# Feature matmuls of an even slab and the opening of the next odd slab re-cut over PE row groups, with fields, weights and semaphores to match

A Trainium2 kernel in raw Bass, reviewed for correctness before it was run.

## The reference

~~~python
import numpy as np
import jax
import jax.numpy as jnp
def _softmax(x, axis=-1):
    return jax.nn.softmax(x, axis=axis)
def _gelu(x):
    return jax.nn.gelu(x, approximate=True)
def _silu(x):
    return jax.nn.silu(x)
def _sigmoid(x):
    return jax.nn.sigmoid(x)
def _layernorm(x, axis=-1, eps=1e-05):
    m = jnp.mean(x, axis=axis, keepdims=True)
    v = jnp.var(x, axis=axis, keepdims=True)
    return (x - m) / jnp.sqrt(v + eps)
def _scatter_add(tgt, idx, src, axis=0):
    return tgt.at[idx].add(src)
def _segment_sum(src, seg, n):
    return jax.ops.segment_sum(src, seg, n)
kernel_name = 'mk_rec_standalone_d1_rec_r8_ae1014'
def setup_inputs(seed: int=0):
    np.random.seed(seed)
    _w = jnp.asarray
    def _rec_inputs():
        import jax
        import jax.numpy as jnp
        _rk = jax.random.key(seed)
        r_x0 = -0.000520686 + 1.00062 * jax.random.normal(jax.random.fold_in(_rk, 1), (2048, 32, 32), jnp.float32)
        return r_x0
    r_x0 = _rec_inputs()
    def _L0_rec_setup():
        import jax, jax.numpy as jnp
        import numpy as np
        B, M, D = (256, 32, 32)
        H1, H2 = (128, 64)
        def _cin_layer(x0, x, kernel):
            m = x0.shape[1]
            h_prev = x.shape[1]
            W = kernel.reshape(m, h_prev, kernel.shape[1])
            return jnp.einsum('bmd,bhd,mho->bod', x0, x, W)
        key = jax.random.key(seed)
        ks = jax.random.split(key, 5)
        x0 = jax.random.normal(ks[0], (B, M, D), dtype=jnp.float32)
        k1 = jax.random.normal(ks[1], (M * M, M), dtype=jnp.float32) * 0.05
        k2 = jax.random.normal(ks[2], (M * M, H1), dtype=jnp.float32) * 0.05
        k3 = jax.random.normal(ks[3], (M * H1, H2), dtype=jnp.float32) * 0.05
        kf = jax.random.normal(ks[4], (M + H1 + H2, 1), dtype=jnp.float32) * 0.05
        return {'x0': x0, 'k1': k1, 'k2': k2, 'k3': k3, 'kf': kf}
    _L0_rec_all = _L0_rec_setup()
    _L0_rec_in = {k: v for k, v in _L0_rec_all.items() if k in ('k1', 'k2', 'k3', 'kf')}
    del _L0_rec_all
    return {'r_x0': r_x0, 'L0_rec_k1': _L0_rec_in['k1'], 'L0_rec_k2': _L0_rec_in['k2'], 'L0_rec_k3': _L0_rec_in['k3'], 'L0_rec_kf': _L0_rec_in['kf']}
def reference(r_x0, L0_rec_k1, L0_rec_k2, L0_rec_k3, L0_rec_kf):
    import jax
    import jax.numpy as jnp
    def _L0_rec_ref(x0, k1, k2, k3, kf):
        import jax, jax.numpy as jnp
        import numpy as np
        B, M, D = (256, 32, 32)
        H1, H2 = (128, 64)
        def _cin_layer(x0, x, kernel):
            m = x0.shape[1]
            h_prev = x.shape[1]
            W = kernel.reshape(m, h_prev, kernel.shape[1])
            return jnp.einsum('bmd,bhd,mho->bod', x0, x, W)
        x = x0
        finals = []
        for k in (k1, k2, k3):
            x = _cin_layer(x0, x, k)
            finals.append(jnp.sum(x, axis=-1))
        finals = jnp.concatenate(finals, axis=-1)
        logit = finals @ kf
        return logit
    y = _L0_rec_ref(r_x0, L0_rec_k1, L0_rec_k2, L0_rec_k3, L0_rec_kf)
    return y
_drawn_inputs = setup_inputs
def setup_inputs(seed=0):
    import zlib
    import numpy as np
    out = dict(_drawn_inputs(seed))
    spreads = {}
    factors = {}
    for name, (base, spread) in spreads.items():
        noise = np.random.default_rng([zlib.crc32(name.encode()), seed]).standard_normal(out[name].shape)
        drawn = base * np.exp(spread * noise) if base else spread * noise
        out[name] = jnp.asarray(drawn.astype(out[name].dtype))
    for name, factor in factors.items():
        out[name] = (out[name] * factor).astype(out[name].dtype)
    return out
~~~

## The kernel before

This version passed the check below.

~~~python
from contextlib import ExitStack
import numpy as np
import concourse.bass as bass
from concourse import mybir
F32 = mybir.dt.float32
BF16 = mybir.dt.bfloat16
ALU = mybir.AluOpType
ACT = mybir.ActivationFunctionType
AX = mybir.AxisListType
B, M, D = 2048, 32, 32
H1, H2 = 128, 64
G = M
Q = 4
P = Q * M
CHUNK = 512
CHUNKS = 4
SLAB = CHUNKS * CHUNK
SLABS = B * D // SLAB
PAIR = SLAB // 2
BCH = CHUNK // D
WRAP = 2 * M - 1
NBUF = 4
PARTS = 3
K3_PARTS = 2
ZERO, A, B_, C = (0, 0), (9, 2), (6, 6), (7, 8)
UV, UW, VW, WW = range(4)
TILES = 4
FIRST = {UV: (ZERO, A), UW: (ZERO, B_), VW: (A, C), WW: (B_, C)}
SECOND = {UW: (ZERO, C), VW: (A, B_)}
HALFWAY = slice((Q - 1) * M, P)
ORDERS = (FIRST, {t: pair[::-1] for t, pair in FIRST.items()})
FEATS = slice(0, (Q - 1) * M)
KZ, KF2, KF1, PICK, FOLD = (slice(*ends) for ends in (
    (0, 4 * M), (4 * M, 4 * M + 1), (4 * M + 1, 4 * M + 2), (4 * M + 2, 8 * M + 2), (8 * M + 2, 9 * M + 2)))
def index(pair, q, i):
    return tuple((i + first + step * q) % M for first, step in pair)
def rows_of_tables():
    orders = [[index(FIRST[t], q, i) for q in range(Q) for i in range(M)] for t in range(TILES)]
    rows = [[a * M + c for a, c in o] for o in orders] + [[c * M + a for a, c in o] for o in orders]
    return np.array(rows + [[(p % M) * (M + 1) for p in range(P)]])
def selections():
    pick = np.zeros((M, Q, M), np.float32)
    fold = np.zeros((Q, M, M), np.float32)
    home, fix = {}, np.zeros((P, 2, 2, P), np.float32)
    for q in range(Q):
        for i in range(M):
            for m in index((B_, C), q, i):
                pick[m, q, i] += 1
                fold[q, i, m] -= 1
            for n, t in enumerate((UV, WW)):
                home[frozenset(index(FIRST[t], q, i))] = (n, q * M + i)
    for source, t in enumerate((UW, VW)):
        for q in range(Q):
            for i in range(M):
                n, row = home[frozenset(index(SECOND[t], q, i))]
                fix[q * M + i, n, source, row] += (1, 0.5)[n]
    return (np.tile(pick.reshape(M, P), (CHUNKS, 1)),
            fix.reshape(P, 4 * P), fold.reshape(P, M))
def small(kf, pick, fold):
    kz = np.zeros((P, FOLD.stop), np.float32)
    kz[0:H2, M] = kz[H2:, M + 1] = kf[M + H1:, 0]
    kz[:, 2 * M:KZ.stop] = np.tile(np.eye(M, dtype=np.float32), (Q, 2))
    kz[:, KF2] = kf[M:M + H1]
    kz[:, KF1] = np.tile(kf[0:M], (Q, 1))
    kz[:, PICK] = pick
    kz[:, FOLD] = fold
    return kz
def wait(engine, semaphore, value):
    if not isinstance(value, int) or value > 0:
        engine.wait_ge(semaphore, value)
def cin_kernel(nc, u_rows, v_rows, x_chunks, k1g, k2t, k3p, kz, fixes, out):
    with ExitStack() as ctx:
        def sb(name, shape, dt=F32):
            return ctx.enter_context(nc.sbuf_tensor(name, shape, dt))
        def pb(name, shape):
            return ctx.enter_context(nc.psum_tensor(name, shape, F32))
        def sem(name):
            return ctx.enter_context(nc.semaphore(name))
        us = [sb(f"u_{n}", [P, SLAB]) for n in range(NBUF)]
        vs = [sb(f"v_{n}", [P, SLAB]) for n in range(NBUF)]
        xc = [sb(f"xc_{n}", [P, CHUNK]) for n in range(NBUF)]
        split = [sb(f"split_{p}", [P, PARTS, CHUNK], BF16) for p in range(2)]
        low = [sb(f"low_{p}", [P, CHUNK]) for p in range(2)]
        feat = [sb(f"feat_{p}", [P, SLAB]) for p in range(2)]
        prod = [sb(f"prod_{p}", [P, TILES, SLAB]) for p in range(2)]
        xsb = [sb(f"xsb_{p}", [P, CHUNK]) for p in range(2)]
        xy = [sb(f"xy_{p}", [P, CHUNK]) for p in range(2)]
        k3s = us[NBUF - 1][:].rearrange("p (k h) -> p k h", h=H1)
        k2s = vs[NBUF - 1][:, 0:M * G]
        kzs = sb("kzs", [P, FOLD.stop])
        tt = prod[1][:, UW:, :].rearrange("p t n -> p (t n)")[:, 0:(M + WRAP) * 2 * M]
        t_places = tt.rearrange("p (c a) -> p c a", a=2 * M)
        vts = sb("vts", [P, H1])
        idle = sb("idle", [P, CHUNK], BF16)
        vk = sb("vk", [H1, 2 * M])
        k1s = sb("k1s", [P, 2 * TILES + 1, G])
        w = sb("w", [P, TILES, 2 * G])
        wf = sb("wf", [P, G])
        kf1 = kzs[:, KF1]
        picks = sb("picks", [P, P], BF16)
        fixs = sb("fixs", [P, 4 * P])
        ones = sb("ones", [P, CHUNKS])
        sums = sb("sums", [P, SLABS * BCH])
        result = sb("result", [CHUNKS, SLABS * BCH])
        acc = [[pb(f"acc_{p}_{h}", [P, CHUNK]) for h in range(2)] for p in range(2)]
        rot = pb("rot", [P, SLAB])
        vt_ps, v_ps, t_ps = acc[0][1][:, 0:H1], acc[1][1][:, 0:WRAP], acc[0][0]
        sum_ps = acc[1][1][:, P:2 * P].rearrange("p (t g) -> p t g", g=G)
        fixes_ps = acc[1][0][:, P:P + 4 * G].rearrange("p (n g) -> p n g", g=2 * G)
        fold_ps = [acc[1][0][0:M, 2 * G:3 * G], acc[1][1][2 * M:3 * M, 2 * G:3 * G]]
        rest_ps = acc[1][1][2 * M:, 2 * G:3 * G]
        k2_in, kz_in, k3_in = sem("k2_in"), sem("kz_in"), [sem(f"k3_in{n}") for n in range(K3_PARTS)]
        fix_in, k1_in = sem("fix_in"), sem("k1_in")
        first_in = [[sem(f"first_in{s}{half}") for half in range(2)] for s in range(2)]
        uv_in = [sem(f"uv_in{n}") for n in range(NBUF)]
        xc_in = [sem(f"xc_in{n}") for n in range(NBUF)]
        stored = sem("stored")
        idle_ready, ones_ready = sem("idle_ready"), sem("ones_ready")
        tt_cleared, wf_cleared = sem("tt_cleared"), sem("wf_cleared")
        vt_ready, vts_ready, v_done, v_ready = (sem(n) for n in ("vt_ready", "vts_ready", "v_done", "v_ready"))
        t_ready, tt_ready, sum_ready = sem("t_ready"), [sem(f"tt_ready{n}") for n in range(2)], sem("sum_ready")
        w_ready = [sem(f"w_ready{h}") for h in range(2)]
        fix_ready, fixed = sem("fix_ready"), sem("fixed")
        fold_ready = [sem(f"fold_ready{h}") for h in range(2)]
        wf_ready = [sem(f"wf_ready{h}") for h in range(2)]
        picks_ready = sem("picks_ready")
        high_ready, mid_ready = sem("high_ready"), sem("mid_ready")
        low_ready, split_ready = sem("low_ready"), sem("split_ready")
        first_split = sem("first_split")
        rot_ready = sem("rot_ready")
        uv_ready = sem("uv_ready")
        squares_ready = sem("squares_ready")
        products_ready = sem("products_ready")
        feat_ready = sem("feat_ready")
        first_feat = sem("first_feat")
        taken = sem("taken")
        acc_ready = sem("acc_ready")
        x1_ready = sem("x1_ready")
        x1_copied = sem("x1_copied")
        xy_ready = sem("xy_ready")
        sums_ready = sem("sums_ready")
        logits_ready, result_ready = sem("logits_ready"), [sem(f"result_ready{n}") for n in range(2)]
        block = ctx.enter_context(nc.Block())
        def rows_of(x, s, rows, columns, first=0, width=None):
            return bass.AP(tensor=x.tensor, offset=s * (P * columns) + first,
                           ap=[[columns, rows], [1, width or columns]])
        def diagonal(pair, q, turn):
            (c, dc), (a, da) = pair
            at = ((0 if turn else M) + c + dc * q) * 2 * M + a + da * q
            return tt[:, at:at + (M - 1) * (2 * M + 1) + 1:2 * M + 1]
        def place_t(copy, tiles, ready):
            for j in tiles:
                copy(t_places[quad(j), M + j:2 * M:Q, :], t_ps[quad(j), :].rearrange("p (c a) -> p c a", a=2 * M)
                     ).then_inc(ready, 1)
        def await_read(engine, it, n):
            if n % 2:
                engine.wait_ge(taken, 2 * it + (n + 1) // 2)
            else:
                wait(engine, acc_ready, NBUF * it + n)
        def pair(n):
            return slice(n * PAIR, (n + 1) * PAIR)
        def chunk(c):
            return slice(c * CHUNK, (c + 1) * CHUNK)
        def quad(c):
            return slice(c * M, (c + 1) * M)
        K3_COUNT = M // 2 // K3_PARTS
        LOGIT_PARTS = [(0, SLABS - 1), (SLABS - 1, SLABS)]
        @block.sync
        def _(sp):
            def load_xc(s, n):
                sp.dma_start(xc[n][:], rows_of(x_chunks, s, P, CHUNK)).then_inc(xc_in[n], 16)
            def load(s, n):
                sp.dma_start(us[n][:], rows_of(u_rows, s, P, SLAB)).then_inc(uv_in[n], 16)
                sp.dma_start(vs[n][:], rows_of(v_rows, s, P, SLAB)).then_inc(uv_in[n], 16)
            def load_halves(s, half):
                for r, x in ((us, u_rows), (vs, v_rows)):
                    sp.dma_start(r[s][:, pair(half)], rows_of(x, s, P, SLAB, half * PAIR, PAIR)
                                 ).then_inc(first_in[s][half], 16)
            for n in range(K3_PARTS):
                ks = slice(n * K3_COUNT, (n + 1) * K3_COUNT)
                sp.dma_start(k3s[:, ks, :], k3p[:, ks, :]).then_inc(k3_in[n], 16)
            load_xc(0, 0)
            sp.dma_start(k2s, k2t).then_inc(k2_in, 16)
            sp.dma_start(k1s[:], k1g).then_inc(k1_in, 16)
            load_halves(0, 1)
            sp.dma_start(fixs[:], fixes).then_inc(fix_in, 16)
            load_xc(1, 1)
            load_halves(0, 0)
            load_xc(2, 2)
            load_halves(1, 1)
            load_halves(1, 0)
            load_xc(3, 3)
            load(2, 2)
            sp.wait_ge(t_ready, 1)
            load(3, 3)
            def fetch(s, n):
                if isinstance(s, int) and s == NBUF:
                    sp.wait_ge(first_split, 1)
                else:
                    sp.wait_ge(split_ready, s - NBUF)
                load_xc(s, n)
                read = 4 * (s - NBUF + 1)
                sp.wait_ge(uv_ready, read)
                sp.wait_ge(products_ready, read)
                if isinstance(s, int) and s == NBUF:
                    sp.wait_ge(first_feat, 2)
                else:
                    sp.wait_ge(feat_ready, s - NBUF)
                load(s, n)
            for n in range(NBUF):
                fetch(NBUF + n, n)
            with sp.Fori(2, SLABS // NBUF) as it:
                for n in range(NBUF):
                    fetch(NBUF * it + n, n)
            for n, (s0, s1) in enumerate(LOGIT_PARTS):
                sp.wait_ge(result_ready[n], 1)
                sp.dma_start(bass.AP(tensor=out.tensor, offset=s0 * CHUNKS * BCH,
                                     ap=[[BCH, CHUNKS], [CHUNKS * BCH, s1 - s0], [1, BCH]]),
                             result[:, s0 * BCH:s1 * BCH].rearrange("c (s n) -> c s n", n=BCH)).then_inc(stored, 16)
            sp.wait_ge(stored, 32)
        @block.scalar
        def _(act):
            def square_w(s, p, n):
                nc.scalar.activation(prod[p][:, WW, pair(n)], rot[:, pair(n)], ACT.Square).then_inc(squares_ready, 1)
            def square_fields(s, p, n):
                wait(act, acc_ready, s - 1)
                nc.scalar.activation(feat[p][FEATS, :], us[n][FEATS, :], ACT.Square)
            def copy_fields(p, n):
                nc.scalar.copy(feat[p][quad(3), :], us[n][quad(3), :]).then_inc(feat_ready, 1)
            def square_half(half):
                act.wait_ge(first_in[0][half], 32)
                nc.scalar.activation(feat[0][FEATS, pair(half)], us[0][FEATS, pair(half)], ACT.Square)
            def copy_half(half):
                nc.scalar.copy(feat[0][quad(3), pair(half)], us[0][quad(3), pair(half)]).then_inc(first_feat, 1)
            def split_high(s, p, n):
                wait(act, rot_ready, s - 1)
                nc.scalar.activation(split[p][:, 0, :], xc[n][:], ACT.Copy).then_inc(high_ready, 1)
            def split_mid(s, p):
                act.wait_ge(low_ready, s + 1)
                nc.scalar.activation(split[p][:, 1, :], low[p][:], ACT.Copy).then_inc(mid_ready, 1)
            def take_x1(s, p):
                act.wait_ge(x1_ready, s + 1)
                wait(act, xy_ready, s - 1)
                nc.scalar.copy(xsb[p][:], acc[p][0][:]).then_inc(x1_copied, 1)
            act.dma_start(kzs[:], kz).then_inc(kz_in, 16)
            act.wait_ge(xc_in[0], 16)
            split_high(0, 0, 0)
            split_mid(0, 0)
            act.wait_ge(t_ready, 1)
            act.wait_ge(tt_cleared, 1)
            place_t(nc.scalar.copy, range(1, Q), tt_ready[1])
            act.wait_ge(rot_ready, 1)
            square_w(0, 0, 0)
            act.wait_ge(xc_in[1], 16)
            split_high(1, 1, 1)
            act.wait_ge(sum_ready, 1)
            nc.scalar.copy(w[:, :, G:2 * G], sum_ps).then_inc(w_ready[1], 1)
            act.wait_ge(products_ready, 2)
            square_w(0, 0, 1)
            split_mid(1, 1)
            square_half(1)
            copy_half(1)
            act.wait_ge(xc_in[2], 16)
            split_high(2, 0, 2)
            square_half(0)
            act.wait_ge(rot_ready, 2)
            square_w(1, 1, 0)
            split_mid(2, 0)
            copy_half(0)
            act.wait_ge(products_ready, 6)
            square_w(1, 1, 1)
            for half in range(2):
                act.wait_ge(first_in[1][half], 32)
            square_fields(1, 1, 1)
            def step(it, n):
                s = NBUF * it + n
                p, q = n % 2, (n + 1) % 2
                take_x1(s - 1, q)
                if not isinstance(s, int) or s + 1 < SLABS:
                    act.wait_ge(rot_ready, s + 2)
                    await_read(act, it, n)
                    square_w(s + 1, q, 0)
                    m, turn = (n + 1) % NBUF, it + (n + 1) // NBUF
                    wait(act, uv_in[m], 32 * turn + (32 if m > 1 else 0))
                    if not isinstance(s, int) or s < SLABS - 2:
                        after = (n + 2) % NBUF
                        act.wait_ge(xc_in[after], 16 * (it + (n + 2) // NBUF + 1))
                        split_high(s + 2, p, after)
                    if isinstance(s, int) and s == 1:
                        copy_fields(1, 1)
                        split_mid(3, 1)
                    square_fields(s + 1, q, m)
                    if n % 2 == 0:
                        copy_fields(q, m)
                    act.wait_ge(products_ready, 4 * (s + 1) + 2)
                    square_w(s + 1, q, 1)
                    if not isinstance(s, int) or 1 < s < SLABS - 2:
                        split_mid(s + 2, p)
                    if n % 2:
                        copy_fields(q, m)
            for n in range(1, NBUF):
                step(0, n)
            with act.Fori(1, SLABS // NBUF - 1) as it:
                for n in range(NBUF):
                    step(it, n)
            for n in range(NBUF):
                step(SLABS // NBUF - 1, n)
            take_x1(SLABS - 1, (SLABS - 1) % 2)
            s0, s1 = LOGIT_PARTS[0]
            act.wait_ge(logits_ready, 1)
            nc.scalar.copy(result[:, s0 * BCH:s1 * BCH], rot[0:CHUNKS, s0 * BCH:s1 * BCH]).then_inc(result_ready[0], 1)
        @block.gpsimd
        def _(pool):
            def multiply_uv(p, n, half):
                nc.gpsimd.tensor_tensor(prod[p][:, UV, pair(half)], us[n][:, pair(half)], vs[n][:, pair(half)],
                                        ALU.mult).then_inc(uv_ready, 2)
            def split_low(s, p, n):
                pool.wait_ge(high_ready, s + 1)
                nc.gpsimd.tensor_tensor(low[p][:], xc[n][:], split[p][:, 0, :], ALU.subtract).then_inc(low_ready, 1)
            def split_last(s, p):
                pool.wait_ge(mid_ready, s + 1)
                nc.gpsimd.tensor_tensor(split[p][:, 2, :], low[p][:], split[p][:, 1, :], ALU.subtract
                                        ).then_inc(split_ready, 1)
            nc.gpsimd.memset(tt, 0.0).then_inc(tt_cleared, 1)
            pool.wait_ge(k1_in, 16)
            nc.gpsimd.tensor_tensor(w[:, :, 0:G], k1s[:, 0:TILES, :], k1s[:, TILES:2 * TILES, :], ALU.add
                                    ).then_inc(w_ready[0], 1)
            for half in (1, 0):
                pool.wait_ge(first_in[0][half], 32)
                multiply_uv(0, 0, half)
                if half == 1:
                    split_low(1, 1, 1)
                    split_last(1, 1)
            split_low(2, 0, 2)
            def step(it, n):
                s = NBUF * it + n
                if isinstance(s, int) and s + 1 == SLABS:
                    return
                m, turn = (n + 1) % NBUF, it + (n + 1) // NBUF
                wait(pool, uv_in[m], 32 * turn + (32 if m > 1 else 0))
                await_read(pool, it, n)
                for half in (1, 0):
                    if isinstance(s, int) and s == 0:
                        pool.wait_ge(first_in[1][half], 32)
                    multiply_uv((n + 1) % 2, m, half)
                    if isinstance(s, int) and s == 0:
                        if half == 1:
                            split_last(2, 0)
                    elif half == 1 and (not isinstance(s, int) or s < SLABS - 2):
                        split_low(s + 2, n % 2, (n + 2) % NBUF)
                if not isinstance(s, int) or 1 <= s < SLABS - 2:
                    split_last(s + 2, n % 2)
            for n in range(NBUF):
                step(0, n)
            with pool.Fori(1, SLABS // NBUF - 1) as it:
                for n in range(NBUF):
                    step(it, n)
            for n in range(NBUF):
                step(SLABS // NBUF - 1, n)
        @block.vector
        def _(dve):
            nc.vector.memset(idle[:], 0.0).then_inc(idle_ready, 1)
            nc.vector.memset(wf[:], 0.0).then_inc(wf_cleared, 1)
            nc.vector.memset(ones[:], 0.0).then_inc(ones_ready, 1)
            dve.wait_ge(ones_ready, 1)
            for c in range(CHUNKS):
                nc.vector.memset(ones[quad(c), c:c + 1], 1.0).then_inc(ones_ready, 1)
            dve.wait_ge(kz_in, 16)
            nc.vector.tensor_copy(vk[:, WRAP:], kzs[:, KF2]).then_inc(v_ready, 1)
            nc.vector.tensor_copy(picks[:], kzs[:, PICK]).then_inc(picks_ready, 1)
            def split_low(s):
                dve.wait_ge(high_ready, s + 1)
                nc.vector.tensor_tensor(low[s][:], xc[s][:], split[s][:, 0, :], ALU.subtract).then_inc(low_ready, 1)
            def split_last(s):
                dve.wait_ge(mid_ready, s + 1)
                nc.vector.tensor_tensor(split[s][:, 2, :], low[s][:], split[s][:, 1, :], ALU.subtract
                                        ).then_inc(first_split, 1)
            split_low(0)
            dve.wait_ge(vt_ready, 1)
            nc.vector.tensor_copy(vts[:], vt_ps).then_inc(vts_ready, 1)
            dve.wait_ge(v_done, 1)
            nc.vector.tensor_copy(vk[:, 0:WRAP], v_ps).then_inc(v_ready, 1)
            split_last(0)
            def subtract_fixes():
                dve.wait_ge(fix_ready, 2)
                for n, (t, share) in enumerate(((UV, 1.0), (WW, 0.5))):
                    nc.vector.scalar_tensor_tensor(w[:, t, :], w[:, t, :], share, fixes_ps[:, n, :], ALU.mult,
                                                   ALU.subtract).then_inc(fixed, 1)
            def multiply_w(s, p, n, halves=(1, 0)):
                for half in halves:
                    if isinstance(s, int) and s < 2:
                        dve.wait_ge(first_in[s][half], 32)
                    if half == 0:
                        dve.wait_ge(squares_ready, 2 * s + 1)
                    for t, r in ((UW, us), (VW, vs)):
                        nc.vector.tensor_tensor(prod[p][:, t, pair(half)], rot[:, pair(half)], r[n][:, pair(half)],
                                                ALU.mult).then_inc(products_ready, 1)
            def multiply_xy(s, p):
                dve.wait_ge(x1_copied, s + 1)
                dve.wait_ge(acc_ready, s + 1)
                wait(dve, sums_ready, s - 1)
                nc.vector.scalar_tensor_tensor(xy[p][:], acc[p][1][:], kf1, xsb[p][:], ALU.add, ALU.mult
                                               ).then_inc(xy_ready, 1)
                dve.wait_ge(xy_ready, s + 1)
                nc.vector.tensor_reduce(sums[:, bass.ds(s * BCH, BCH)], xy[p][:].rearrange("p (b d) -> p b d", d=D),
                                        AX.X, ALU.add).then_inc(sums_ready, 1)
            dve.wait_ge(t_ready, 1)
            dve.wait_ge(tt_cleared, 1)
            place_t(nc.vector.tensor_copy, range(1), tt_ready[0])
            dve.wait_ge(rot_ready, 1)
            multiply_w(0, 0, 0, (1,))
            subtract_fixes()
            multiply_w(0, 0, 0, (0,))
            dve.wait_ge(wf_cleared, 1)
            dve.wait_ge(fold_ready[0], 1)
            nc.vector.tensor_tensor(wf[quad(0), :], k1s[quad(0), 2 * TILES, :], fold_ps[0], ALU.add
                                    ).then_inc(wf_ready[0], 1)
            dve.wait_ge(fold_ready[1], 1)
            nc.vector.tensor_copy(wf[2 * M:, :], rest_ps).then_inc(wf_ready[1], 1)
            def step(it, n):
                s = NBUF * it + n
                p, q = n % 2, (n + 1) % 2
                if not isinstance(s, int) or s >= 1:
                    multiply_xy(s - 1, q)
                if not isinstance(s, int) or s < SLABS - 1:
                    dve.wait_ge(rot_ready, s + 2)
                    m, turn = (n + 1) % NBUF, it + (n + 1) // NBUF
                    wait(dve, uv_in[m], 32 * turn + (32 if m > 1 else 0))
                    multiply_w(s + 1, q, m)
            for n in range(NBUF):
                step(0, n)
            with dve.Fori(1, SLABS // NBUF - 1) as it:
                for n in range(NBUF):
                    step(it, n)
            for n in range(NBUF):
                step(SLABS // NBUF - 1, n)
            multiply_xy(SLABS - 1, (SLABS - 1) % 2)
            s0, s1 = LOGIT_PARTS[1]
            dve.wait_ge(logits_ready, 2)
            nc.vector.tensor_copy(result[:, s0 * BCH:s1 * BCH], rot[0:CHUNKS, CHUNK:CHUNK + (s1 - s0) * BCH]
                                  ).then_inc(result_ready[1], 1)
        @block.tensor
        def _(pe):
            def rotate(p):
                for part in range(PARTS):
                    for c in range(CHUNKS):
                        mm = nc.tensor.matmul(rot[:, chunk(c)], picks[quad(c), :], split[p][quad(c), part, :],
                                              start=(part == 0), stop=(part == PARTS - 1))
                mm.then_inc(rot_ready, 1)
            def contract(s, h, p, tiles, first):
                for t in tiles:
                    if t == UV:
                        pe.wait_ge(uv_ready, 4 * s + 4)
                    elif t == WW:
                        pe.wait_ge(squares_ready, 2 * s + 2)
                    else:
                        pe.wait_ge(products_ready, 4 * s + (3 if t == UW else 4))
                    for c in range(CHUNKS):
                        mm = nc.tensor.matmul(acc[p][h][quad(c), :], w[:, t, h * G:(h + 1) * G], prod[p][:, t, chunk(c)],
                                              start=(t == first), stop=(first is None and t == tiles[-1]),
                                              skip_group_check=True)
                return mm
            def features(p, opens=False):
                for h, rows in enumerate((slice(0, 2 * M), slice(2 * M, 4 * M))):
                    for c in range(CHUNKS):
                        mm = nc.tensor.matmul(acc[p][h][quad(c), :], wf[rows, :], feat[p][rows, chunk(c)], start=opens,
                                              stop=not opens, skip_group_check=True)
                    if h == 0 and not opens:
                        mm.then_inc(x1_ready, 1)
                if not opens:
                    mm.then_inc(acc_ready, 1)
            def fixes_of_w():
                for n in range(2):
                    for source, t in enumerate((UW, VW)):
                        at = (2 * n + source) * P
                        mm = nc.tensor.matmul(fixes_ps[:, n, :], fixs[:, at:at + P], w[:, t, :],
                                              start=(source == 0), stop=(source == 1))
                    mm.then_inc(fix_ready, 1)
            def tables_of_t():
                for t in range(TILES):
                    parts = [[(order[t], turn) for n, order in enumerate(ORDERS) if (n, t, q) != (1, VW, Q - 1)
                              for turn in range(1 + (order[t][0][0] + order[t][0][1] * q > 0))] for q in range(Q)]
                    for k in range(max(len(of) for of in parts)):
                        for q, of in enumerate(parts):
                            if k < len(of):
                                mm = nc.tensor.matmul(sum_ps[quad(q), t, :], diagonal(of[k][0], q, of[k][1]),
                                                      kzs[:, 2 * M:3 * M], start=(k == 0), stop=(k == len(of) - 1),
                                                      skip_group_check=True)
                mm.then_inc(sum_ready, 1)
            def fold(h):
                pe.wait_ge(fixed, 2)
                mm = nc.tensor.matmul(fold_ps[h], kzs[:, FOLD], w[:, WW, h * G:(h + 1) * G], start=True,
                                      stop=(h == 0), skip_group_check=True)
                if h == 1:
                    nc.tensor.matmul(fold_ps[1], diagonal((ZERO, ZERO), 0, 0), kzs[:, 2 * M:3 * M], start=False,
                                     stop=True, skip_group_check=True)
                    mm = nc.tensor.matmul(rest_ps[M:, :], t_places[:, M:2 * M, WRAP], kzs[:, 2 * M:3 * M], start=True,
                                          stop=True, skip_group_check=True)
                mm.then_inc(fold_ready[h], 1)
            def logits(n):
                s0, s1 = LOGIT_PARTS[n]
                nc.tensor.matmul(rot[0:CHUNKS, n * CHUNK:n * CHUNK + (s1 - s0) * BCH], ones[:],
                                 sums[:, s0 * BCH:s1 * BCH], start=True, stop=True).then_inc(logits_ready, 1)
            def keep_clock_up(bank, count):
                for _ in range(count):
                    nc.tensor.matmul(bank[:], idle[:, 0:P], idle[:], start=True, stop=True)
            pe.wait_ge(idle_ready, 1)
            keep_clock_up(acc[1][0], 10)
            pe.wait_ge(kz_in, 16)
            for n in range(K3_PARTS):
                pe.wait_ge(k3_in[n], 16)
                for j in range(K3_COUNT):
                    k = n * K3_COUNT + j
                    mm = nc.tensor.matmul(vt_ps[quad(k % Q), :], kzs[:, M - 2 * k:2 * M - 2 * k], k3s[:, k, :],
                                          start=(k < Q), stop=(k >= M // 2 - Q), skip_group_check=True)
                if n == 0:
                    keep_clock_up(acc[1][0], 3)
            mm.then_inc(vt_ready, 1)
            keep_clock_up(acc[1][0], 2)
            pe.wait_ge(vts_ready, 1)
            nc.tensor.matmul(v_ps, vts[:], kzs[:, 2 * M:2 * M + WRAP], start=True, stop=True).then_inc(v_done, 1)
            keep_clock_up(acc[1][0], 2)
            pe.wait_ge(v_ready, 2)
            pe.wait_ge(k2_in, 16)
            for c in range(M):
                at = c // Q * 2 * M
                mm = nc.tensor.matmul(t_ps[quad(c % Q), at:at + 2 * M], k2s[:, c * G:(c + 1) * G], vk[:],
                                      start=True, stop=True, skip_group_check=True)
            mm.then_inc(t_ready, 1)
            keep_clock_up(acc[0][1], 2)
            pe.wait_ge(picks_ready, 1)
            pe.wait_ge(first_split, 1)
            rotate(0)
            pe.wait_ge(tt_ready[0], 1)
            pe.wait_ge(tt_ready[1], 3)
            tables_of_t()
            for h in range(2):
                pe.wait_ge(w_ready[h], 1)
            pe.wait_ge(fix_in, 16)
            fixes_of_w()
            fold(0)
            contract(0, 0, 0, (WW,), WW)
            fold(1)
            contract(0, 1, 0, (WW,), WW)
            contract(0, 0, 0, (UW, VW), WW)
            pe.wait_ge(split_ready, 1)
            rotate(1)
            contract(0, 1, 0, (UW, VW), WW)
            contract(0, 0, 0, (UV,), WW)
            contract(0, 1, 0, (UV,), WW).then_inc(taken, 1)
            pe.wait_ge(first_feat, 2)
            for h in range(2):
                pe.wait_ge(wf_ready[h], 1)
            features(0)
            def step(it, n):
                s = NBUF * it + n
                p = n % 2
                if not isinstance(s, int) or s + 1 < SLABS:
                    pe.wait_ge(split_ready, s + 1)
                    pe.wait_ge(products_ready, 4 * s + 4)
                    pe.wait_ge(squares_ready, 2 * s + 2)
                    rotate((n + 1) % 2)
                tiles = (UV, WW, UW, VW)
                wait(pe, xy_ready, s - 1)
                if isinstance(s, int) and s == 1:
                    for h in range(2):
                        contract(1, h, 1, (WW, UW, VW, UV), WW)
                    pe.wait_ge(feat_ready, 1)
                    features(1)
                    return
                if n % 2:
                    contract(s, 0, p, tiles, None).then_inc(x1_ready, 1)
                    contract(s, 1, p, tiles, None).then_inc(acc_ready, 1)
                    return
                contract(s, 0, p, tiles, UV)
                contract(s, 1, p, tiles[:-1], UV)
                pe.wait_ge(xy_ready, s)
                pe.wait_ge(feat_ready, s + 1)
                contract(s, 1, p, tiles[-1:], UV).then_inc(taken, 1)
                features(p)
                features(1 - p, opens=True)
            for n in range(1, NBUF):
                step(0, n)
            with pe.Fori(1, SLABS // NBUF - 1) as it:
                for n in range(NBUF):
                    step(it, n)
            for n in range(NBUF):
                step(SLABS // NBUF - 1, n)
            pe.wait_ge(ones_ready, 1 + CHUNKS)
            pe.wait_ge(sums_ready, SLABS - 1)
            logits(0)
            pe.wait_ge(sums_ready, SLABS)
            logits(1)
def kernel(r_x0, L0_rec_k1, L0_rec_k2, L0_rec_k3, L0_rec_kf):
    import concourse.bacc as bacc
    from concourse.bass_utils import run_bass_kernel_spmd
    x = np.asarray(r_x0).transpose(1, 0, 2).reshape(M, SLABS, SLAB).transpose(1, 0, 2)
    pick, fixes, fold = selections()
    k1g = np.asarray(L0_rec_k1)[rows_of_tables()]
    k1g[TILES + VW, HALFWAY] = 0
    def shifted(shift):
        first, step = shift
        return np.ascontiguousarray(x[:, [(i + first + step * q) % M for q in range(Q) for i in range(M)]])
    arrays = {
        "u_rows": shifted(ZERO),
        "v_rows": shifted(A),
        "x_chunks": np.ascontiguousarray(x.reshape(SLABS, M, CHUNKS, CHUNK).transpose(0, 2, 1, 3)),
        "k1g": np.ascontiguousarray(k1g.transpose(1, 0, 2)),
        "k2t": np.ascontiguousarray(np.asarray(L0_rec_k2).T),
        "k3p": np.ascontiguousarray(np.asarray(L0_rec_k3).reshape(M // 2, 2, H1, H2).transpose(1, 3, 0, 2)
                                    ).reshape(P, M // 2, H1),
        "kz": small(np.asarray(L0_rec_kf), pick, fold),
        "fixes": fixes,
    }
    nc = bacc.Bacc("TRN2", target_bir_lowering=False, num_devices=1)
    ins = [nc.dram_tensor(n, a.shape, mybir.dt.from_np(a.dtype), kind="ExternalInput").ap()
           for n, a in arrays.items()]
    out = nc.dram_tensor("logit", (B, 1), F32, kind="ExternalOutput").ap()
    cin_kernel(nc, *ins, out)
    return run_bass_kernel_spmd(nc, [arrays], core_ids=[0]).results[0]["logit"]
~~~

## The change

The feature matmuls use only part of the array's rows, so the change repacks them so that matmuls on disjoint row groups run side by side. For odd slabs `feat` holds squares and plain fields in quads 0 and 1 for the second half of each chunk, and in quads 2 and 3 for the first half. A second weight table, `wy`, serves the lower rows, and `wf` carries the x1 weights in both quads 0 and 1. `features_of_two` then closes the even slab and opens the odd one in an interleaved order, and `half_opened` keeps two row tiles from writing one PSUM bank at the same time.

~~~diff
--- before.py
+++ after.py
@@ -26,8 +26,9 @@
 UV, UW, VW, WW = range(4)
 TILES = 4
 FIRST = {UV: (ZERO, A), UW: (ZERO, B_), VW: (A, C), WW: (B_, C)}
 SECOND = {UW: (ZERO, C), VW: (A, B_)}
+LOWER, UPPER = slice(0, 2 * M), slice(2 * M, P)
 HALFWAY = slice((Q - 1) * M, P)
 ORDERS = (FIRST, {t: pair[::-1] for t, pair in FIRST.items()})
 FEATS = slice(0, (Q - 1) * M)
 KZ, KF2, KF1, PICK, FOLD = (slice(*ends) for ends in (
@@ -95,8 +96,9 @@
         vk = sb("vk", [H1, 2 * M])
         k1s = sb("k1s", [P, 2 * TILES + 1, G])
         w = sb("w", [P, TILES, 2 * G])
         wf = sb("wf", [P, G])
+        wy = sb("wy", [2 * M, G])
         kf1 = kzs[:, KF1]
         picks = sb("picks", [P, P], BF16)
         fixs = sb("fixs", [P, 4 * P])
         ones = sb("ones", [P, CHUNKS])
@@ -106,24 +108,24 @@
         rot = pb("rot", [P, SLAB])
         vt_ps, v_ps, t_ps = acc[0][1][:, 0:H1], acc[1][1][:, 0:WRAP], acc[0][0]
         sum_ps = acc[1][1][:, P:2 * P].rearrange("p (t g) -> p t g", g=G)
         fixes_ps = acc[1][0][:, P:P + 4 * G].rearrange("p (n g) -> p n g", g=2 * G)
-        fold_ps = [acc[1][0][0:M, 2 * G:3 * G], acc[1][1][2 * M:3 * M, 2 * G:3 * G]]
-        rest_ps = acc[1][1][2 * M:, 2 * G:3 * G]
+        fold_ps = acc[1][0][0:2 * M, 2 * G:3 * G]
+        rest_ps = acc[1][1][:, 2 * G:3 * G]
         k2_in, kz_in, k3_in = sem("k2_in"), sem("kz_in"), [sem(f"k3_in{n}") for n in range(K3_PARTS)]
         fix_in, k1_in = sem("fix_in"), sem("k1_in")
         first_in = [[sem(f"first_in{s}{half}") for half in range(2)] for s in range(2)]
         uv_in = [sem(f"uv_in{n}") for n in range(NBUF)]
         xc_in = [sem(f"xc_in{n}") for n in range(NBUF)]
         stored = sem("stored")
         idle_ready, ones_ready = sem("idle_ready"), sem("ones_ready")
-        tt_cleared, wf_cleared = sem("tt_cleared"), sem("wf_cleared")
+        tt_cleared = sem("tt_cleared")
         vt_ready, vts_ready, v_done, v_ready = (sem(n) for n in ("vt_ready", "vts_ready", "v_done", "v_ready"))
         t_ready, tt_ready, sum_ready = sem("t_ready"), [sem(f"tt_ready{n}") for n in range(2)], sem("sum_ready")
         w_ready = [sem(f"w_ready{h}") for h in range(2)]
         fix_ready, fixed = sem("fix_ready"), sem("fixed")
         fold_ready = [sem(f"fold_ready{h}") for h in range(2)]
-        wf_ready = [sem(f"wf_ready{h}") for h in range(2)]
+        wf_ready, wy_ready = [sem(f"wf_ready{h}") for h in range(2)], sem("wy_ready")
         picks_ready = sem("picks_ready")
         high_ready, mid_ready = sem("high_ready"), sem("mid_ready")
         low_ready, split_ready = sem("low_ready"), sem("split_ready")
         first_split = sem("first_split")
@@ -132,8 +134,9 @@
         squares_ready = sem("squares_ready")
         products_ready = sem("products_ready")
         feat_ready = sem("feat_ready")
         first_feat = sem("first_feat")
+        half_opened = sem("half_opened")
         taken = sem("taken")
         acc_ready = sem("acc_ready")
         x1_ready = sem("x1_ready")
         x1_copied = sem("x1_copied")
@@ -158,8 +161,12 @@
             else:
                 wait(engine, acc_ready, NBUF * it + n)
         def pair(n):
             return slice(n * PAIR, (n + 1) * PAIR)
+        def part(half):
+            return slice(half * CHUNK // 2, (half + 1) * CHUNK // 2)
+        def by_chunk(x):
+            return x[:].rearrange("p (c n) -> p c n", n=CHUNK)
         def chunk(c):
             return slice(c * CHUNK, (c + 1) * CHUNK)
         def quad(c):
             return slice(c * M, (c + 1) * M)
@@ -226,8 +233,17 @@
                 wait(act, acc_ready, s - 1)
                 nc.scalar.activation(feat[p][FEATS, :], us[n][FEATS, :], ACT.Square)
             def copy_fields(p, n):
                 nc.scalar.copy(feat[p][quad(3), :], us[n][quad(3), :]).then_inc(feat_ready, 1)
+            def square_odd_fields(s, p, n):
+                act.wait_ge(acc_ready, s - 1)
+                for half, rows in enumerate((FEATS, quad(0))):
+                    nc.scalar.activation(by_chunk(feat[p])[rows, :, part(half)], by_chunk(us[n])[rows, :, part(half)],
+                                         ACT.Square)
+            def copy_odd_fields(p, n):
+                for half, q in enumerate((3, 1)):
+                    copy = nc.scalar.copy(by_chunk(feat[p])[quad(q), :, part(half)], by_chunk(us[n])[quad(q), :, part(half)])
+                copy.then_inc(feat_ready, 1)
             def square_half(half):
                 act.wait_ge(first_in[0][half], 32)
                 nc.scalar.activation(feat[0][FEATS, pair(half)], us[0][FEATS, pair(half)], ACT.Square)
             def copy_half(half):
@@ -288,11 +304,13 @@
                         split_high(s + 2, p, after)
                     if isinstance(s, int) and s == 1:
                         copy_fields(1, 1)
                         split_mid(3, 1)
-                    square_fields(s + 1, q, m)
-                    if n % 2 == 0:
-                        copy_fields(q, m)
+                    if n % 2:
+                        square_fields(s + 1, q, m)
+                    else:
+                        square_odd_fields(s + 1, q, m)
+                        copy_odd_fields(q, m)
                     act.wait_ge(products_ready, 4 * (s + 1) + 2)
                     square_w(s + 1, q, 1)
                     if not isinstance(s, int) or 1 < s < SLABS - 2:
                         split_mid(s + 2, p)
@@ -359,9 +377,8 @@
                 step(SLABS // NBUF - 1, n)
         @block.vector
         def _(dve):
             nc.vector.memset(idle[:], 0.0).then_inc(idle_ready, 1)
-            nc.vector.memset(wf[:], 0.0).then_inc(wf_cleared, 1)
             nc.vector.memset(ones[:], 0.0).then_inc(ones_ready, 1)
             dve.wait_ge(ones_ready, 1)
             for c in range(CHUNKS):
                 nc.vector.memset(ones[quad(c), c:c + 1], 1.0).then_inc(ones_ready, 1)
@@ -410,14 +427,14 @@
             dve.wait_ge(rot_ready, 1)
             multiply_w(0, 0, 0, (1,))
             subtract_fixes()
             multiply_w(0, 0, 0, (0,))
-            dve.wait_ge(wf_cleared, 1)
             dve.wait_ge(fold_ready[0], 1)
-            nc.vector.tensor_tensor(wf[quad(0), :], k1s[quad(0), 2 * TILES, :], fold_ps[0], ALU.add
+            nc.vector.tensor_tensor(wf[0:2 * M, :], k1s[0:2 * M, 2 * TILES, :], fold_ps, ALU.add
                                     ).then_inc(wf_ready[0], 1)
             dve.wait_ge(fold_ready[1], 1)
-            nc.vector.tensor_copy(wf[2 * M:, :], rest_ps).then_inc(wf_ready[1], 1)
+            nc.vector.tensor_copy(wf[2 * M:, :], rest_ps[2 * M:, :]).then_inc(wf_ready[1], 1)
+            nc.vector.tensor_copy(wy[:], rest_ps[0:2 * M, :]).then_inc(wy_ready, 1)
             def step(it, n):
                 s = NBUF * it + n
                 p, q = n % 2, (n + 1) % 2
                 if not isinstance(s, int) or s >= 1:
@@ -459,17 +476,24 @@
                         mm = nc.tensor.matmul(acc[p][h][quad(c), :], w[:, t, h * G:(h + 1) * G], prod[p][:, t, chunk(c)],
                                               start=(t == first), stop=(first is None and t == tiles[-1]),
                                               skip_group_check=True)
                 return mm
-            def features(p, opens=False):
-                for h, rows in enumerate((slice(0, 2 * M), slice(2 * M, 4 * M))):
-                    for c in range(CHUNKS):
-                        mm = nc.tensor.matmul(acc[p][h][quad(c), :], wf[rows, :], feat[p][rows, chunk(c)], start=opens,
-                                              stop=not opens, skip_group_check=True)
-                    if h == 0 and not opens:
-                        mm.then_inc(x1_ready, 1)
-                if not opens:
-                    mm.then_inc(acc_ready, 1)
+            def feature(p, h, weights, rows, opens, columns=slice(0, CHUNK)):
+                for c in range(CHUNKS):
+                    mm = nc.tensor.matmul(acc[p][h][quad(c), columns], weights[rows, :],
+                                          by_chunk(feat[p])[rows, c, columns], start=opens, stop=not opens,
+                                          skip_group_check=True)
+                return mm
+            def features(p):
+                feature(p, 0, wf, quad(0), False).then_inc(x1_ready, 1)
+                feature(p, 1, wf, UPPER, False).then_inc(acc_ready, 1)
+            def features_of_two(p, count):
+                feature(p, 1, wf, UPPER, False)
+                feature(1 - p, 1, wy, LOWER, True, part(1)).then_inc(half_opened, 1)
+                feature(p, 0, wf, quad(1), False).then_inc(x1_ready, 1)
+                feature(1 - p, 0, wf, quad(0), True).then_inc(acc_ready, 1)
+                pe.wait_ge(half_opened, count)
+                feature(1 - p, 1, wf, UPPER, True, part(0))
             def fixes_of_w():
                 for n in range(2):
                     for source, t in enumerate((UW, VW)):
                         at = (2 * n + source) * P
@@ -488,15 +512,18 @@
                                                       skip_group_check=True)
                 mm.then_inc(sum_ready, 1)
             def fold(h):
                 pe.wait_ge(fixed, 2)
-                mm = nc.tensor.matmul(fold_ps[h], kzs[:, FOLD], w[:, WW, h * G:(h + 1) * G], start=True,
-                                      stop=(h == 0), skip_group_check=True)
+                for q in (0, 1) if h == 0 else (0, 2):
+                    mm = nc.tensor.matmul((fold_ps if h == 0 else rest_ps)[quad(q), :], kzs[:, FOLD],
+                                          w[:, WW, h * G:(h + 1) * G], start=True, stop=(h == 0), skip_group_check=True)
                 if h == 1:
-                    nc.tensor.matmul(fold_ps[1], diagonal((ZERO, ZERO), 0, 0), kzs[:, 2 * M:3 * M], start=False,
-                                     stop=True, skip_group_check=True)
-                    mm = nc.tensor.matmul(rest_ps[M:, :], t_places[:, M:2 * M, WRAP], kzs[:, 2 * M:3 * M], start=True,
-                                          stop=True, skip_group_check=True)
+                    for q in (0, 2):
+                        nc.tensor.matmul(rest_ps[quad(q), :], diagonal((ZERO, ZERO), 0, 0), kzs[:, 2 * M:3 * M],
+                                         start=False, stop=True, skip_group_check=True)
+                    for q in (1, 3):
+                        mm = nc.tensor.matmul(rest_ps[quad(q), :], t_places[:, M:2 * M, WRAP], kzs[:, 2 * M:3 * M],
+                                              start=True, stop=True, skip_group_check=True)
                 mm.then_inc(fold_ready[h], 1)
             def logits(n):
                 s0, s1 = LOGIT_PARTS[n]
                 nc.tensor.matmul(rot[0:CHUNKS, n * CHUNK:n * CHUNK + (s1 - s0) * BCH], ones[:],
@@ -550,8 +577,9 @@
             contract(0, 1, 0, (UV,), WW).then_inc(taken, 1)
             pe.wait_ge(first_feat, 2)
             for h in range(2):
                 pe.wait_ge(wf_ready[h], 1)
+            pe.wait_ge(wy_ready, 1)
             features(0)
             def step(it, n):
                 s = NBUF * it + n
                 p = n % 2
@@ -576,10 +604,9 @@
                 contract(s, 1, p, tiles[:-1], UV)
                 pe.wait_ge(xy_ready, s)
                 pe.wait_ge(feat_ready, s + 1)
                 contract(s, 1, p, tiles[-1:], UV).then_inc(taken, 1)
-                features(p)
-                features(1 - p, opens=True)
+                features_of_two(p, 2 * it + n // 2)
             for n in range(1, NBUF):
                 step(0, n)
             with pe.Fori(1, SLABS // NBUF - 1) as it:
                 for n in range(NBUF):
~~~

## The check

The check is the build for the chip, then a run in the instruction-level simulator with its race detector on. The run must end, and the outputs must be finite and agree with the reference within bounds. The ways it can end:

A. it passes
B. a data race: two accesses to the same memory (SBUF, PSUM or DRAM) that nothing orders, a PSUM bank conflict among them
C. a semaphore race: a wait that different increments can meet, or an increment or clear that is not ordered with a wait and can change what the wait sees
D. deadlock or hang: instructions wait on each other for ever, whether the build finds the cycle, the simulator stops, or the run times out
E. NaN or inf turns up in an output or on the way
F. wrong values: finite, but they differ from the reference by more than the check allows
G. a read of memory that was never written or still holds another tile's data, or an access out of bounds
H. the build refuses the kernel: no space, an operand or instruction that the hardware rules do not allow, or a check of the builder such as low-precision accumulation
I. the chip stops the program with an error

## The review, before the run

**Weights.** `fold(0)` writes quads 0 and 1 of `fold_ps`, and DVE adds `k1s[0:2 * M, 2 * TILES, :]`. Those rows repeat per quad through `(p % M) * (M + 1)`, so dropping the `wf` memset leaves nothing unwritten. `fold(1)` fills all four quads of `rest_ps`: 0 and 2 hold fold plus diagonal, 1 and 3 the linear table. Its interleaved starts lie in different quadrants. `wf[2 * M:]` and `wy` copy matching halves. PE waits for both `wf_ready` and for `wy_ready` before `features(0)`, so slab 1 cannot overwrite `acc[1]` while DVE still reads it. Safe.

**Odd-slab `feat`.** Quad 0 is squared over both parts, and quads 1 and 2 of part 0 are squared as well. Quad 3 of part 0 and quad 1 of part 1 are copies. The reads are LOWER/part 1, quad 0 over all columns, and UPPER/part 0. Each reads what was written. Slab 1 keeps the plain layout, and `features(1)` expects that. Safe.

**Reuse of `feat` and `us`.** `acc_ready` for an even slab now fires on the quad-0 opening matmul, which follows both reads of `feat[p]` in PE order. For odd slabs, `acc_ready >= s - 1` follows the last opening read two slabs earlier. `feat_ready` sits on the last ACT copy, so the reload of `us` stays ordered. Safe.

**Counts.** `half_opened` rises once per call. The calls at s = 2, 4, 6, …, 30 wait for `2 * it + n // 2` = 1, 2, 3, …, 15. PE waits only on its own earlier matmul, so there is no deadlock and no ambiguous wait. `x1_ready` and `acc_ready` still rise once per slab.

**Banks against readers.** `pe.wait_ge(xy_ready, s)` frees both banks of `acc[1 - p]` before they are opened. ACT and DVE then read `acc[p][0]` and `acc[p][1]`, which PE no longer writes. The concurrent row tiles use different banks, and the one shared bank is guarded by `half_opened`. Safe.

**Build.** `wy` costs 128 bytes per partition, all start partitions are multiples of 32, and the `by_chunk` slices are ordinary 3-D patterns. Safe.

**Written-bits of `acc[1 - p][1]`.** This place deserves the least trust. The bank is opened twice:

- `feature(1 - p, 1, wy, LOWER, True, part(1))` writes columns 256–511.
- `feature(1 - p, 1, wf, UPPER, True, part(0))` writes columns 0–255.

Both pass `opens=True`, so both reach the matmul as `start=opens`. The Trainium skill, "PSUM — Partial Sum Buffer", says a starting matmul clears the written-bits of the whole 2 KiB bank on the quadrants it writes, whatever columns it writes. `acc` is `[P, CHUNK]` fp32, exactly one bank, and both calls cover the same quadrant for each c.

After the first call, bits 256–511 are set. After the second, only bits 0–255 are set. The data in 256–511 survives with its bits clear.

The next odd step runs `contract(s, 1, p, tiles, None)`, in which `start=(t == first)` is never true. Its UV matmul adds in columns 0–255 but overwrites in 256–511. The square and linear terms there are lost. `half_opened` orders the two openings and so makes the clear deterministic; it does not prevent it. The second opening needed `start=False`, which would overwrite anyway on bits the first had cleared.

The loss affects slabs 3, 5, …, 31, in 8 of the 16 batch rows of every chunk, roughly a quarter of the logits. With weights near 0.05, the lost linear term is about 0.028·√32 ≈ 0.16 per element, beside a quadratic part of about 0.35 and `kf1` of about 0.05. That is far above rounding error. Everything stays finite, and `skip_group_check=True` silences a group check that might object. The before version never reopened a bank and quadrant over a group still to be continued, so its pass does not vouch for this pattern.

A 0.08, B 0.04, C 0.01, D 0.02, E 0.01, F 0.80, G 0.01, H 0.03, I 0.00.

Forecast: F

## The result

The version gave wrong values.

~~~text
output 0 (2048, 1): relative error 8.050e-01 (under 2e-2 is asked for); farthest at (972, 0): 95.83472442626953 for -9.030376434326172
~~~

## The repair

A later version passed the same check. Against the failing version:

~~~diff
--- before.py
+++ after.py
@@ -477,22 +477,20 @@
                                               start=(t == first), stop=(first is None and t == tiles[-1]),
                                               skip_group_check=True)
                 return mm
-            def feature(p, h, weights, rows, opens, columns=slice(0, CHUNK)):
+            def feature(p, h, weights, rows, opens, closes, columns=slice(0, CHUNK)):
                 for c in range(CHUNKS):
                     mm = nc.tensor.matmul(acc[p][h][quad(c), columns], weights[rows, :],
-                                          by_chunk(feat[p])[rows, c, columns], start=opens, stop=not opens,
+                                          by_chunk(feat[p])[rows, c, columns], start=opens, stop=closes,
                                           skip_group_check=True)
                 return mm
             def features(p):
-                feature(p, 0, wf, quad(0), False).then_inc(x1_ready, 1)
-                feature(p, 1, wf, UPPER, False).then_inc(acc_ready, 1)
-            def features_of_two(p, count):
-                feature(p, 1, wf, UPPER, False)
-                feature(1 - p, 1, wy, LOWER, True, part(1)).then_inc(half_opened, 1)
-                feature(p, 0, wf, quad(1), False).then_inc(x1_ready, 1)
-                feature(1 - p, 0, wf, quad(0), True).then_inc(acc_ready, 1)
-                pe.wait_ge(half_opened, count)
-                feature(1 - p, 1, wf, UPPER, True, part(0))
+                feature(p, 0, wf, quad(0), False, True).then_inc(x1_ready, 1)
+                feature(p, 1, wf, UPPER, False, True).then_inc(acc_ready, 1)
+            def features_of_two(p):
+                feature(p, 1, wf, UPPER, False, True)
+                feature(1 - p, 1, wy, LOWER, True, False, part(1)).then_inc(half_opened, 1)
+                feature(p, 0, wf, quad(1), False, True).then_inc(x1_ready, 1)
+                feature(1 - p, 0, wf, quad(0), True, False).then_inc(acc_ready, 1)
             def fixes_of_w():
                 for n in range(2):
                     for source, t in enumerate((UW, VW)):
@@ -587,7 +585,13 @@
                     pe.wait_ge(split_ready, s + 1)
                     pe.wait_ge(products_ready, 4 * s + 4)
                     pe.wait_ge(squares_ready, 2 * s + 2)
+                    if n % 2 and (not isinstance(s, int) or s > 1):
+                        pe.wait_ge(half_opened, 2 * it + n // 2)
                     rotate((n + 1) % 2)
+                if n % 2 and (not isinstance(s, int) or s > 1):
+                    if isinstance(s, int) and s + 1 == SLABS:
+                        pe.wait_ge(half_opened, SLABS // 2 - 1)
+                    feature(p, 1, wf, UPPER, False, False, part(0))
                 tiles = (UV, WW, UW, VW)
                 wait(pe, xy_ready, s - 1)
                 if isinstance(s, int) and s == 1:
@@ -605,7 +609,7 @@
                 pe.wait_ge(xy_ready, s)
                 pe.wait_ge(feat_ready, s + 1)
                 contract(s, 1, p, tiles[-1:], UV).then_inc(taken, 1)
-                features_of_two(p, 2 * it + n // 2)
+                features_of_two(p)
             for n in range(1, NBUF):
                 step(0, n)
             with pe.Fori(1, SLABS // NBUF - 1) as it:
~~~

## Which parts matter

Each of these was run through the same check:

- only the part of the repair at lines 487 to 495 (from `feature(p, 0, wf, quad(0), False).then_inc(x1_ready, 1)`) of the failing version: was refused by the build ("AssertionError: ap=AP(tensor=PSumTensorHandle(name='acc_0_0', shape=VecI64([128, 512]), dtype=dt.float32, base_partition=0, manual_sbuf_range=None, manual_base_name=None, donated_from=None), offset=1, ap=[[512, 32]], const_val=None, runtime_checks=(), dep_tracking_offset=None) /   line 459, in cin_kernel: @block.tensor /   line 580, in _: features(0)")
- the repair without its part at lines 480 to 483 (from `def feature(p, h, weights, rows, opens, columns=slice(0, CHUNK)):`) of the failing version: was refused by the build ("AssertionError: ap=AP(tensor=PSumTensorHandle(name='acc_0_0', shape=VecI64([128, 512]), dtype=dt.float32, base_partition=0, manual_sbuf_range=None, manual_base_name=None, donated_from=None), offset=1, ap=[[512, 32]], const_val=None, runtime_checks=(), dep_tracking_offset=None) /   line 459, in cin_kernel: @block.tensor /   line 580, in _: features(0)")
- the repair without its part at lines 590 to 591 (from `rotate((n + 1) % 2)`) of the failing version: gave wrong values, as before

## Why

**The fault.** `features_of_two` opens the bank `acc[1 - p][1]` twice for one odd slab:

- `feature(1 - p, 1, wy, LOWER, True, part(1)).then_inc(half_opened, 1)` writes columns 256–511.
- `feature(1 - p, 1, wf, UPPER, True, part(0))` writes columns 0–255.

Both pass `opens=True`, which becomes `start=opens`. For each chunk `c` both write `quad(c)`, so they hit the same bank and quadrant. A starting matmul clears the written-bits of the whole 2 KiB bank in that quadrant, not only of its own columns (the Trainium skill, "PSUM — Partial Sum Buffer").

The order is fixed, since both run on PE and the second follows `pe.wait_ge(half_opened, count)`. The first call sets bits 256–511. The second clears them and sets bits 0–255. The values in 256–511 stay, with their bits clear.

The next odd step runs `contract(s, 1, p, tiles, None)`, where `start=(t == first)` is false for every tile. Its first tile, `UV`, adds in columns 0–255 and overwrites in 256–511. The square and linear terms of the second half-chunk are lost. The result stays finite.

**The message fits.** A slab holds 2048 / 32 = 64 batch rows, so row 972 is in slab 15, which is odd, at position 12. Position 12 is chunk 0, columns 384–415, inside the lost half. One row does not show the whole pattern, but it lands where the arithmetic says.

**The repair.** The call for `part(0)` leaves `features_of_two` and returns in the odd step as `feature(p, 1, wf, UPPER, False, False, part(0))`. Now only one start clears the bank. Columns 0–255 have clear bits, so this matmul overwrites there; it leaves 256–511 alone. `contract` then adds in all 512 columns. This cures the loss of the terms; it does not hide it.

The new `closes` argument lets a call have neither `start` nor `stop`, which `stop=not opens` could not express. The moved wait on `half_opened`, with its extra case for the last slab, keeps the ordering between the two row tiles at the new place. Putting the call after `rotate` changes when it runs; the bit arithmetic does not need that move.

**Runs of parts.** Two variants were refused because calls and signature disagreed: with the old `feature`, the sixth argument `True` binds to `columns`, hence `offset=1, ap=[[512, 32]]`. They say nothing about the values.

The repair without the addition after `rotate` still gave wrong values. It never issues the `part(0)` matmul, so by the code columns 0–255 lose their terms instead. It shows that this matmul must be there, not that `start` alone was the cause.

**Not settled.** The smallest edit, the last line of `features_of_two` with `False` for `True`, was not run. It would also set `stop=True` in the middle of the group. The skill page finds no effect of that flag on hardware; how the builder or simulator treats it here is not shown.

## On a chip

Yes. By the skill page on PSUM, trn2 clears the written-bits over the whole bank in each written quadrant, so the next matmul without a start overwrites the first half-opening. The page says that this gives wrong numbers and no error; no chip run is shown.

## The review in hindsight

The forecast was right. The deciding step was to follow the bits of `acc[1 - p][1]` through both openings and into `contract(s, 1, p, tiles, None)`. It also saw that `half_opened` orders the two openings without preventing the clear. Its remedy, `start=False` on the second opening, is what the repair's moved call uses.

One flaw is in the size estimate: "the lost linear term is about 0.028·√32 ≈ 0.16 per element". The review had just said that the square terms are lost too, but it sized only the linear one. Those squares carry the `fold` weights that offset the excess in the `WW` products. The reported relative error of 8.050e-01 left no doubt about the verdict, but the estimate covers only part of the loss.

## What to carry to other kernels

When one opening matmul is split by columns and the earlier part's group is still to be continued when the next part is issued, count the starts per PSUM bank and 32-partition quadrant: only the first issued there may start, and the later ones must run without a start and overwrite on the cleared bits. Then follow the bits to the next accumulating matmul, since the loss shows only there. A semaphore between two starts orders the clear but does not prevent it. Map the worst output index back to slab, chunk and column, to test whether it falls in the predicted half.
